# A change to a kernel

A Trainium2 kernel in raw Bass. Each change is traced through the code before it is run; then its result is given, and at the end why.

## The kernel

This version passes the check below. Parts that the changes do not touch are left out, as marked.

~~~python
from contextlib import ExitStack
import numpy as np
import concourse.bass as bass
from concourse import mybir
F = mybir.dt.float32
FR = mybir.dt.float32r
ALU = mybir.AluOpType
ACT = mybir.ActivationFunctionType
AX = mybir.AxisListType
NT, NC, D = 32, 8, 256
NG = 3 * NC
EPS = 1e-5
# ... lines 13 to 21 left out
def plan():
# ... lines 23 to 30 left out
    def tail(g, last, nxt, fill):
        fill = list(fill)
        ahead = front(nxt) if nxt is not None else []
        def on_():
            if ahead:
                o.extend(ahead.pop(0))
        def more():
            if fill:
                o.extend(fill.pop(0))
        on_()
        if g is not None:
            o.append(("atl", g, 1))
        on_()
        if g is not None:
            o.extend([("wo", g, 1), ("ln1", g, 1)])
        on_()
        if g is not None:
            o.extend([("ln1n", g, 1), ("ln1g", g, 1)])
        if last is not None:
            o.extend([("fin", last, 0), ("fin", last, 1)])
            if last // NC == 2 and last % NC:
                o.append(("fm", last - 1, 1))
# ... lines 53 to 56 left out
        if last is not None:
            o.append(("ln2", last))
        more()
        on_()
        if g is not None:
            o.extend([("ht", g, 0), ("ht", g, 1)])
        on_()
        if last is not None:
            o.append(("ln2n", last))
        if nxt is not None:
            o.extend([("kt", nxt, 0), ("kt", nxt, 1)])
        while fill:
            more()
    def second_norm(g, t):
        if g // NC < 2:
            steps = {2: [("ln2g", g, 0), ("ln2g", g, 1)]}
        else:
            steps = {0: [("xl", g), ("fxg", g, 0)], 1: [("fx", g, 0)], 2: [("fxg", g, 1), ("fx", g, 1), ("xst", g)],
                     4: [("fln", g)], 5: [("fn", g, 0), ("fn", g, 1)], 7: [("fm", g, 0)]}
# ... lines 76 to 127 stand in the diff
        return ([piece(l, "w1", 0) + piece(l, "w1", 2), piece(l, "w1", 1) + piece(l, "w2", 0)],
                [piece(l, "w1", 3) + piece(l, "w2", 1), piece(l, "w2", 2), piece(l, "w2", 3)])
    o.extend([("consts",), ("pin", 0), ("wmod", 0), ("silu",), ("cst2",)])
    o.extend([("pst", 0), ("mod", 0), ("pn", 0), ("pm", 0)])
    weights(0, "wq")
    o.extend([("xt", 0, 0), ("xt", 0, 1), ("rows", 0)])
    weights(0, "wk")
    o.append(("rowv", 0))
    weights(0, "wv")
    o.extend([("xb", 0), ("wmod", 1), ("wmod", 2), ("pin", 1), ("cin",)])
    tail(None, None, 0, [[("pst", 1), ("pn", 1), ("mod", 1)], [("pm", 1), ("mod", 2)], piece(0, "wo", 0)])
    for g in range(NG):
        l, c = divmod(g, NC)
        nxt = g + 1 if g + 1 < NG else None
# ... lines 142 to 151 left out
        if g == 0:
            ahead[3] += [("rows", 1), ("rowv", 1)]
        if c == NC - 1 and l < 2:
            ahead = [piece(l + 1, nm, 0) for nm in ("wq", "wk", "wv")]
            later = [piece(l + 1, "wo", 0)]
        if c == NC - 1 and l == 2:
            ahead = [piece(3, "wqkv", p) for p in range(3)]
        if c == 1 and l == 1:
            later[1] += [("rows", 2), ("rowv", 2)]
        if l == 1 and c in (2, 3):
            ahead = [[("mod2", 3 * c - 4, h)] for h in (0, 1)]
        units(g, g - 1 if g else None, g - 2 if g > 1 else None, nxt, ahead)
# ... lines 164 to 177 stand in the diff
              10: [("fm", g - 1, 0), ("fm", g - 1, 1)], 12: [("fxg", g, 0)], 13: [("fx", g, 0)], 14: [("fxg", g, 1)],
              15: [("fx", g, 1), ("xst", g)], 17: [("fln", g)], 18: [("fn", g, 0)], 19: [("fn", g, 1)], 20: [("fm", g, 0), ("fm", g, 1)]}
    for l in range(2):
        o.append(("table", l))
        attention(o, l, behind, early)
        if l == 0:
            o.append(("rowsB", 1))
        hidden(o, l)
        behind = {1: [("fe", 0, NC - 1, 0), ("fe", 0, NC - 1, 1)]}
    o.append(("end",))
    return o
ROUND = {
    "PE": [("bx", None, 3), ("bs", 0, 0), ("bw", 1, -1), ("bt", 0, 1), ("bq", None, 2), ("bw", 2, -1), ("bs", 1, 0),
            ("bw", 3, -1), ("bm", 0, -1), ("bm", 1, -1), ("bkk", None, 2), ("bt", 1, 1), ("bw", 0, 0), ("bwo", None, -1),
            ("bv", None, 2)],
    "ACT": [("bxa", None, 3), ("bwa", 1, -1), ("bqt", None, 1), ("bqa", None, 2), ("bwa", 3, -1), ("se", 0, 0),
            ("bo", None, -1), ("se", 1, 0), ("bka", None, 2), ("bkt", None, 1), ("se", 3, 0), ("bl", None, 2), ("se", 2, 0),
            ("bva", None, 2)],
    "POOL": [("brot", 1, 1), ("bp", 0, 0), ("br0", 0, 2), ("bp", 1, 0), ("brot", 0, 2), ("bp", 2, 0), ("bp", 3, 0),
            ("br0", 1, 2), ("btab", None, 3)],
    "DVE": [("bkr", None, 1), ("bxl", None, 3), ("sx", 0, 0), ("bwv", 2, -1), ("bias", 0, 0), ("sx", 1, 0), ("rp", 0, 0),
            ("bqv", None, 2), ("bol", None, -1), ("bias", 1, 0), ("bkv", None, 2), ("bwv", 0, 0), ("rp", 1, 0),
            ("bwx", None, -1), ("bn", None, 2), ("rp", 2, 0), ("rp", 3, 0)],
    "SP": [("btin", None, 4)],
}
BANKS = {("bs", 0): (4, 0), ("bs", 1): (1, 2), "bx": 6, "bq": 5, "bkk": 3, "bv": 5,
         ("bt", 0): 1, ("bt", 1): 6, ("bw", 0): 4, ("bw", 1): 2, ("bw", 2): 6, ("bw", 3): 3, "bwo": 0}
def attention(o, l, behind, early):
    first, last = NT * l, NT * l + NT - 1
    beside, amid = {}, {}
    def add(u, *steps):
        beside.setdefault(u, []).extend(steps)
    def load(u, nm, *which, stage=1):
        for p in which:
            key = (3 + 2 * l + (nm in ("w1B", "w2B")), nm, p)
            add(u - stage, ("wstage", *key))
            if nm == "w2B":
                amid.setdefault((u, *("bkv", None)), []).append(("wload", *key))
            else:
                add(u, ("wload", *key))
    if l:
        load(first - 3, "wqkv", 0, 1, 2)
# ... lines 220 to 252 left out
        for hb in range(6):
# ... lines 254 to 265 left out
        for hb in range(6):
# ... lines 267 to 275 left out
        for hb in range(6):
# ... lines 277 to 309 left out
            if c:
                put(c + 1, "fxl")
EVENTS = {
    "cin": ["cin"], "silu": ["mod_x", "mod_s"], "mod": ["mod_pe", "mod_b"], "mod2": ["mod2"],
    "rows": ["om"], "pst": ["p_ag", "p_rs"], "pn": ["p_n"], "pm": ["p_m0", "p_m1"],
    "xt": ["xt_pe", "xt_hi", "xt_lo"], "xb": ["xb"], "proj": ["proj_pe", "proj"], "feat": ["feat_pe", "feat"],
    "vp": ["vp_pe", "vp"], "kt": ["kt_pe", "kt"], "scan": ["scan", "qz"], "den": ["den_pe", "den"], "rec": ["rec"],
# ... lines 317 to 323 stand in the diff
    "bqa": ["bq_a"], "bqv": ["bq_v"], "br0": ["br0"], "brot": ["brot"], "bkk": ["bk_pe"], "bka": ["bk_a"], "bkv": ["bk_s"], "bl": ["bl"],
    "bn": ["bk_n"], "bkr": ["bk_v"], "bv": ["bv_pe"], "bva": ["bv"], "bt": ["bt_pe"], "bqt": ["bt_q"], "bkt": ["bt_k"],
    "bs": ["bs_pe"], "sx": ["sm_x"], "bias": ["sm_v"], "se": ["sm_a"], "rp": ["rden"], "bp": ["bp"], "bw": ["bw_pe"], "bwa": ["bw_a"],
    "bwv": ["bw_v"], "bm": ["bm_pe"], "bo": ["bo_a"], "bol": ["bo_v"], "bwo": ["bwo_pe"], "bwx": ["bwo"],
    "fg": ["fg"], "fxb": ["fxb"], "fnn": ["fnn"], "ft": ["ft_pe"], "fth": ["ft_hi"], "ftl": ["ft_lo"], "fgate": ["fgate_pe"],
    "fgl": ["gelu"], "fup": ["fup_pe"], "fgg": ["fgg"], "frh": ["frh"], "flo": ["flo"], "fdn": ["fdn_pe"], "fe": ["fe"], "fo": ["fo"],
# ... lines 330 to 336 stand in the diff
    return out
def build(nc, ctx, ins, out):
    order = plan()
    count, nth = {}, {}
    staged = [tuple(key) for kind, *key in order if kind == "wstage"]
    assert staged == [tuple(key) for kind, *key in order if kind == "wload"]
    def lo_by_vector(*piece):
        return staged.index(piece) % 2 == 0
# ... lines 345 to 348 left out
    S = {ev: ctx.enter_context(nc.semaphore("s_" + ev)) for ev in count}
    def on(ev, *key):
        return S[ev], nth[(ev, *key)]
    def semaphore(name):
        return ctx.enter_context(nc.semaphore("s_" + name))
    def sb(name, shape, dt=F):
        return ctx.enter_context(nc.sbuf_tensor(name, shape, dt))
# ... lines 356 to 358 left out
    R = sb("R", [128, 6, 512], FR)
    G = sb("G", [128, 25, 512])
    VT = sb("VT", [128, 1600])
# ... lines 362 to 365 left out
    CST = sb("CST", [128, 5, 128])
# ... lines 367 to 376 left out
    PS = ctx.enter_context(nc.psum_tensor("PS", [128, 8, 512], F))
    V = VT[:, 0:1536].rearrange("p (t e) -> p t e", t=4)
# ... lines 379 to 381 left out
    IDN, BM, HM, CM, SG = (CST[:, i, :] for i in range(5))
# ... lines 383 to 386 left out
    def FK(m):
        return G[:, 6 + m, :]
# ... lines 389 to 392 left out
    def AW(n):
        return G[:, 12 + n % 4, :]
    def Z(g, i):
        return G[:, 16 + 2 * (g % 2) + i, :]
    def HF(n):
        return G[:, 20 + n % 2, :]
    def PB(i):
        return G[:, 22 + i, :]
    REC = G[:, 24, :]
    SILU = G[:, 16, :]
    def WM(j, k):
        return G[:, (12, 18, 20)[j] + k, :]
    def QS(i):
        return G[:, i, :]
    def SQB(i):
        return G[:, 2 + i, :]
    def T2(i):
        return G[:, 4 + i, :]
    def VB(u):
        return G[:, 6 + u % 4, :]
    def QT(u):
        return G[:, 10 + u % 2, :]
    def KT(u):
        return G[:, 12 + u % 3, :]
    def PR(q):
        return G[:, (15, 16, 17, 20)[q], :]
    def PT(q):
        return MOD[:, q - 2, 0:2 * D] if q > 1 else G[:, (21, 24)[q], :]
    def HZ(c, k):
        return G[:, (14 if c % 2 else 23) - k, :]
    def GG(n):
        return G[:, 6 + n % 3, :]
    def XO(c, i):
        return G[:, 9 + 2 * (c % 2) + i, :]
# ... lines 427 to 430 left out
    bank, held = {}, {}
    TAKES = {"xt": "xt_lo", "proj": "proj", "feat": "feat", "vp": "vp", "kt": "kt", "pairs": "mask", "den": "den",
             "wo": "wo", "ht": "ht_lo", "up": "relu",
             "bx": "bx_lo", "bq": "bq_v", "bkk": "bk_n", "bv": "bv", "bt": None, "bs": "sm_a", "bw": None,
             "bwo": "bwo",
             "ft": "ft_lo", "fgate": "gelu", "fup": "fgg"}
    ring, former, at = [4, 5, 6, 7], {}, 0
# ... lines 438 to 443 stand in the diff
            former[3] = ("att", *key)
        if kind == "bol":
# ... lines 446 to 456 stand in the diff
            else:
                b = fixed if q is None else fixed[q]
            place = (kind, *key) if q is None else (kind, *key, q)
            bank[place] = b
            held[place] = former.get(b)
            former[b] = (taken, key[0], 2 * key[1] + q) if kind == "bs" else (taken, key[0]) if kind == "bt" else (taken, *key)
    def P(kind, *key):
        return PS[:, bank[(kind, *key)], :]
    def given_back(kind, *key):
        return on(*held[(kind, *key)])
    def has_former(kind, *key):
        return held[(kind, *key)] is not None
# ... lines 469 to 472 left out
    s_rows = semaphore("rows")
# ... lines 474 to 485 left out
    STGN = {piece: s for s, piece in enumerate(staged)}
    def w_src(ph, nm, p):
        l = ph if ph < 3 else (ph - 3) // 2
        if nm in ("wq", "wk", "wv", "wo"):
# ... lines 490 to 510 left out
        for at, n, q, _ in w_src(ph, nm, p):
# ... lines 512 to 540 left out
    def bcast(ap, n):
        return ap.unsqueeze(1).broadcast_to([128, n, ap.shape[1]])
    def inner(ap, n):
        return ap.unsqueeze(2).broadcast_to([128, ap.shape[1], n])
    def pair(ap):
        return ap.rearrange("p (t d) -> p t d", t=2)
# ... lines 547 to 574 left out
    def hb_at(n):
        return divmod(n, 8)
    def fhb_at(n):
        lc, hb = divmod(n, 6)
# ... lines 579 to 583 left out
        if kind in ("pst", "ln1", "ln2", "fln", "frs"):
# ... lines 585 to 592 left out
    def tensor(e):
        def mm(o, l, r, start):
            return e.matmul(o, l, r, start=start, stop=True, skip_group_check=True)
# ... lines 596 to 603 left out
        def bank_free(*step):
            if has_former(*step):
                e.wait_ge(*given_back(*step))
# ... lines 607 to 609 left out
        def mod(j):
# ... lines 611 to 613 left out
            else:
                e.wait_ge(*on("mod_b", j - 1))
# ... lines 616 to 619 left out
        def xt(g, k):
# ... lines 621 to 626 left out
            p = P("xt", g, k)
# ... lines 628 to 630 left out
        def proj(g, i):
# ... lines 632 to 636 left out
            bank_free("proj", g, i)
# ... lines 638 to 641 left out
        def feat(g, i):
# ... lines 643 to 648 left out
            bank_free("feat", g, i)
            mm(P("feat", g, i), OM[:, l % 2, :], QF(i), True)
            mm(P("feat", g, i), HM, SQ(i), False).then_inc(S["feat_pe"], 1)
        def vp(g, i):
            if g % NC == 0:
                weights_ready(g // NC, "wv")
            bank_free("vp", g, i)
            p = P("vp", g, i)
# ... lines 657 to 660 left out
            t.then_inc(S["vp_pe"], 1)
        def kt(g, i):
            e.wait_ge(*on("feat", g, 3))
            bank_free("kt", g, i)
            p = P("kt", g, i)
            for j in range(2):
                for m in range(2):
                    t = tr(p[:, D * j + 128 * m:D * j + 128 * m + 128], FK(m)[:, 128 * (2 * i + j):128 * (2 * i + j) + 128])
# ... lines 669 to 681 stand in the diff
        def half_free(g, j):
            if j % 2 == 0:
                if g or j:
                    e.wait_ge(*on("att", *half_before(g, j // 2)))
        def inter(g, j):
            tile = 4 * g + j
            half_free(g, j)
            e.wait_ge(*on("sbd", *tile_before(g, j)))
            for m in range(2):
                mm(num(m, j), SBD[:, tile % 2, m, :], FQ(m, 0)[:, 128 * j:128 * j + 128], j % 2 == 0 and m == 0)
        def sums(g, t):
            j = t // 2
            tile = 4 * g + j
            if t % 4 == 0:
                if tile % 16 == 0:
# ... lines 697 to 709 stand in the diff
            if j % 2 == 0:
                e.wait_ge(*on("kt", g, j // 2))
                e.wait_ge(*on("vp", g, j // 2))
            if tile % 16:
                e.wait_ge(*on("sbd", *tile_before(g, j)))
            elif tile:
                e.wait_ge(*on("sbd", *divmod(tile - 2, 4)))
            for m in range(2):
                t = mm(PS[:, 2, 128 * m:128 * m + 128].rearrange("p (q a d) -> p q a d", q=4, a=2),
                       tile_of(QF, j)[:, 128 * m:128 * m + 128], V5[:, j, 4 * m:4 * m + 4, 0:3:2, :], tile % 16 == 0 and m == 0)
            t.then_inc(S["state_pe"], 1)
        def den(g, i):
            e.wait_ge(*on("qz", g, 1))
            bank_free("den", g, i)
            for m in range(2):
                t = mm(pair(P("den", g, i))[:, m, :], BM, SQ(m)[:, 256 * i:256 * i + 256], m == 0)
            t.then_inc(S["den_pe"], 1)
        def wo(g, i):
            e.wait_ge(*on("at_lo", g, i))
            if g % NC == 0:
                weights_ready(g // NC, "wo")
            bank_free("wo", g, i)
            p = P("wo", g, i)
            for j in range(2):
                for k in range(2):
                    t = mm3(p[:, D * j:D * j + D], turned(g % 2, k, 128 * (2 * i + j), 128),
                            [a[:, 256 * k:256 * k + 256] for a in wt("wo", 0, 512)], j == 0 and k == 0)
            t.then_inc(S["wo_pe"], 1)
        def ht(g, i):
            e.wait_ge(*on("ln1g", g, i))
            bank_free("ht", g, i)
            for k in range(2):
                for j in range(2):
                    t = tr(pair(P("ht", g, i))[:, k, 128 * j:128 * j + 128], Z(g, i)[:, D * j + 128 * k:D * j + 128 * k + 128])
            t.then_inc(S["ht_pe"], 1)
        def up(g, hb):
            if hb == 0:
                e.wait_ge(*on("ht_lo", g, 1))
            if g % NC == 0 and hb % 4 == 0:
                for p in (hb // 4, 2 + hb // 4):
                    for what in piece_ready(g // NC, "w1", p):
                        e.wait_ge(*what)
            bank_free("up", g, hb)
            for k in range(2):
                t = mm3(P("up", g, hb), wt("w1", 1024 * k + 128 * hb, 128), turned(g % 2, k, 0, 512), k == 0)
            t.then_inc(S["up_pe"], 1)
        def dn(g, hb):
            if hb == 0:
                if g:
# ... lines 759 to 764 stand in the diff
            e.wait_ge(*lo_event(g, hb))
            r = 2 * (n_hb(g, hb) % 3)
            for j in range(4):
                t = mm3(PS[:, j // 2, D * (j % 2):D * (j % 2) + D], (R[:, r, 128 * j:128 * j + 128], R[:, r + 1, 128 * j:128 * j + 128]),
                        wt("w2", 256 * hb, 256), hb == 0 and j % 2 == 0)
            t.then_inc(S["dn_pe"], 1)
        def bx(u):
# ... lines 772 to 778 left out
            bank_free("bx", u)
            for k in range(2):
                i = tr(P("bx", u)[:, 128 * k:128 * k + 128], X[:, t, 128 * k:128 * k + 128])
# ... lines 782 to 792 left out
        def bq(u):
            e.wait_ge(*on("bx_lo", u))
            third_ready(u, 0)
            bank_free("bq", u)
            qkv(P("bq", u), u, 0).then_inc(S["bq_pe"], 1)
        def bkk(u):
            third_ready(u, 1)
            bank_free("bkk", u)
            qkv(P("bkk", u), u, 512).then_inc(S["bk_pe"], 1)
        def bv(u):
            third_ready(u, 2)
            bank_free("bv", u)
            qkv(P("bv", u), u, 1024).then_inc(S["bv_pe"], 1)
        def bt(u, i):
            e.wait_ge(*(on("brot", u, i)))
# ... lines 808 to 812 left out
        def bs(u, n):
# ... lines 814 to 818 left out
            for i in range(2):
                hp = 128 * (2 * n + i)
                for kb in range(0 if u % 16 else 1, 2):
                    for par in range(2):
                        rows = slice(64 * par, 64 * par + 64)
# ... lines 824 to 907 left out
    def scalar(e):
# ... lines 909 to 916 left out
        def turn_hi(step, key, slot, pe, hi):
            return e.copy(TH[:, slot, key[-1], 0:512], P(step, *key)).then_inc(S[hi], 1)
        def xt(g, k):
            e.wait_ge(*on("xt_pe", g, k))
            if g > 1 and k == 0:
                e.wait_ge(*on("up_pe", g - 2, 7))
# ... lines 923 to 936 left out
        def feat(g, i):
# ... lines 938 to 947 left out
            else:
                af(FK(m), p, ACT.Exp, bias=BLN).then_inc(S["feat"], 1)
        def kt(g, i):
            e.wait_ge(*on("kt_pe", g, i))
            e.wait_ge(*on("feat_pe", g, 3))
            e.copy(QF(i), P("kt", g, i)).then_inc(S["kt"], 1)
# ... lines 954 to 958 left out
        def att(g, i):
            e.wait_ge(*on("att", g, i))
            if i == 0:
                e.wait_ge(*on("vp_pe", g, 1))
            e.copy(TH[:, g % 2, :, 256 * i:256 * i + 256], pair(REC)).then_inc(S["at_hi"], 1)
        def ht(g, i):
            e.wait_ge(*on("ht_pe", g, i))
            e.wait_ge(*on("wo_pe", g, 1))
            e.copy(TH[:, g % 2, :, 256 * i:256 * i + 256], pair(P("ht", g, i))).then_inc(S["ht_hi"], 1)
        def up(g, hb):
            n = n_hb(g, hb)
            e.wait_ge(*on("up_pe", g, hb))
# ... lines 971 to 976 stand in the diff
                e.wait_ge(*on("bv_pe", u - 4))
            if u % NT >= 3:
                e.wait_ge(*on("bx_lo", u - 3))
            if u == NT:
                e.wait_ge(*on("fup_pe", 0, NC - 2, 5))
            a = 1 + SUB * (u % 4)
            e.copy(TH[:, 0, :, a:a + 128], P("bx", u)[:, 0:256].rearrange("p (k n) -> p k n", k=2)).then_inc(S["bx_hi"], 1)
        def bqa(u):
# ... lines 985 to 987 left out
            e.copy(QS(0), P("bq", u))
            if u % NT:
                e.wait_ge(*on("brot", u - 1, 0))
            af(SQB(0), P("bq", u), ACT.Square).then_inc(S["bq_a"], 1)
        def bka(u):
            e.wait_ge(*on("bk_pe", u))
            if u % NT:
                e.wait_ge(*on("brot", u - 1, 1))
            af(SQB(1), P("bkk", u), ACT.Square).then_inc(S["bk_a"], 1)
        def bl(u):
# ... lines 998 to 1005 left out
            af(s[:, 48:64], s[:, 16:32], ACT.Copy, scale=3.0).then_inc(S["bl"], 1)
        def bva(u):
# ... lines 1008 to 1012 left out
            e.copy(VB(u), P("bv", u)).then_inc(S["bv"], 1)
        def bqt(u):
# ... lines 1015 to 1017 left out
            e.copy(QT(u), P("bt", u, 0)).then_inc(S["bt_q"], 1)
        def bkt(u):
# ... lines 1020 to 1022 left out
            e.copy(KT(u), P("bt", u, 1)).then_inc(S["bt_k"], 1)
        def se(u, q):
# ... lines 1025 to 1028 left out
            if u == 0 and q:
                e.wait_ge(*on("zdone", NG - 2, 1))
# ... lines 1031 to 1037 left out
        def bwa(u, q):
# ... lines 1039 to 1041 left out
            if u % 16:
                e.copy(PT(q), P("bw", u, q)).then_inc(S["bw_a"], 1)
            else:
                e.copy(pair(PT(q))[:, :, 128:256], pair(P("bw", u, q))[:, :, 128:256]).then_inc(S["bw_a"], 1)
        def bo(u):
# ... lines 1047 to 1049 left out
            e.copy(R[:, 2 * (u % 3), :], PS[:, 7, :]).then_inc(S["bo_a"], 1)
        def fth(l, c, k):
# ... lines 1052 to 1056 left out
            e.copy(TH[:, c % 2, k, 0:512], P("ft", l, c, k)).then_inc(S["ft_hi"], 1)
# ... lines 1058 to 1065 left out
        def frh(l, c, hb):
# ... lines 1067 to 1070 left out
            e.copy(R[:, 2 * (n % 3), :], GG(n)).then_inc(S["frh"], 1)
# ... lines 1072 to 1076 left out
    def vector(e):
# ... lines 1078 to 1084 left out
        def tt(o, a, b, op):
            return e.tensor_tensor(o, a, b, op)
# ... lines 1087 to 1145 left out
        def mod(j):
# ... lines 1147 to 1155 left out
            i.then_inc(S["mod_b"], 1)
        def mod2(k, h):
            r = MOD[:, :, D * k:D * k + D]
            sg, ab = pair(PB(0)), pair(PB(1))
            if h == 0:
                e.wait_ge(*(on("p_m0", NC - 1) if k == 2 else on("mod2", 2, 1)))
                ts(sg, r, 0.0, 2.0, ALU.is_ge, ALU.mult)
                stt(ab, r, -1.0, r, ALU.mult, ALU.max).then_inc(S["mod2"], 1)
            else:
# ... lines 1165 to 1167 left out
                stt(r, sg, -1.0, ab, ALU.add, ALU.mult).then_inc(S["mod2"], 1)
# ... lines 1169 to 1175 left out
        def pm(c):
            b = c // 4
            e.wait_ge(*on("mod_b", 0))
            e.wait_ge(*on("p_n", c))
            n = mark(tt(pair(PB(1)), pair(PB(1)), bcast(MOD[:, b, D:2 * D], 2), ALU.mult))
            e.wait_ge(own_v, n)
            tt(xpair(c, 1), pair(PB(1)), bcast(MOD[:, b, 0:D], 2), ALU.add).then_inc(S["p_m1"], 1)
# ... lines 1183 to 1186 left out
        def xt(g, k):
            turn_lo("xt", (g, k), g % 2, "xt_hi", "xt_lo")
        def ht(g, i):
            e.wait_ge(*on("ht_hi", g, i))
            cols = slice(256 * i, 256 * i + 256)
            tt(TL[:, g % 2, :, cols], pair(P("ht", g, i)), TH[:, g % 2, :, cols].bitcast(F), ALU.subtract).then_inc(S["ht_lo"], 1)
        def vp(g, i):
# ... lines 1194 to 1201 left out
            for j in range(2):
                t = tt(V5[:, 2 * i + j, :, 0:3:2, :], pair(P("vp", g, i))[:, j, :].rearrange("p (q a d) -> p q a d", q=8, a=2),
                       BB[:, l % 2, 0, :].rearrange("p (q a d) -> p q a d", q=8, a=2), ALU.add)
            t.then_inc(S["vp"], 1)
        def scan(g, m):
            e.wait_ge(*on("feat", g, 2 + m))
            if g % 4:
                e.wait_ge(*on("scan", g - 1, m))
            n = mark(e.tensor_tensor_scan(SQ(m), ONE.broadcast_to([128, 512]), FK(m), CAR[:, m:m + 1] if g % 4 else 0.0,
                                          ALU.mult, ALU.add))
            e.wait_ge(own_v, n)
            e.tensor_copy(CAR[:, m:m + 1], SQ(m)[:, 511:512]).then_inc(S["scan"], 1)
        def rec(g, i, q):
            if q == 0:
                e.wait_ge(*on("den", g, i))
            c = REC[:, 128 * q:128 * q + 128]
            e.reciprocal(c, c).then_inc(S["rec"], 1)
        def pairs(g, t):
            e.wait_ge(*on("pairs_pe", g, t))
# ... lines 1221 to 1228 stand in the diff
            e.wait_ge(*on("sums_pe", g, 4 * i + 3))
            tt(REC, PS[:, 3, :], REC, ALU.mult).then_inc(S["att"], 1)
        def atl(g, i):
            e.wait_ge(*on("at_hi", g, i))
            cols = slice(256 * i, 256 * i + 256)
            tt(TL[:, g % 2, :, cols], pair(REC), TH[:, g % 2, :, cols].bitcast(F), ALU.subtract).then_inc(S["at_lo"], 1)
        def state(g, j):
            new = (4 * g + j + 1) % 2
            e.wait_ge(*on("state_pe", g, j))
            tt(SBD[:, new, :, :], pair(PS[:, 2, 0:256]), bcast(BM, 2), ALU.mult).then_inc(S["sbd"], 1)
        def wo(g, i):
            e.wait_ge(*on("wo_pe", g, i))
            e.wait_ge(*on("xb", g))
            if g >= 2 and i == 0:
                e.wait_ge(*on("zdone", g - 2, 1))
            tt(pair(Z(g, i)), pair(P("wo", g, i)), xpair(g % NC, i), ALU.add).then_inc(S["wo"], 1)
        def ztiles(g):
            return [[tile_of(lambda i: Z(g, i), j)] for j in range(4)]
        def ln1(g, i):
            e.wait_ge(*on("wo", g, i))
            stats(ztiles(g)[2 * i:2 * i + 2], ln_slot("ln1", (g, i)), "ln1_ag")
        def ln1n(g, i):
# ... lines 1251 to 1263 stand in the diff
        def fin(g, i):
            e.wait_ge(*on("dn_pe", g, 7))
            e.wait_ge(*on("hb2", g))
            tt(Z(g, i), PS[:, i, :], Z(g, i), ALU.add).then_inc(S["fin"], 1)
        def ln2(g):
            e.wait_ge(*on("fin", g, 1))
            stats(ztiles(g), ln_slot("ln2", (g,)), "ln2_ag")
        def ln2n(g):
            e.wait_ge(*on("ln2_rs", g))
            scaled(ztiles(g), ztiles(g), mv("ln2", g)).then_inc(S["ln2n"], 1)
        def fln(g):
            e.wait_ge(*on("zdone", g, 1))
            stats([[tile_of(PB, j)] for j in range(4)], ln_slot("fln", (g,)), "fln_ag")
# ... lines 1277 to 1283 left out
        def fn(g, i):
            c, js = g % NC, (2 * i, 2 * i + 1)
            e.wait_ge(*on("fln_rs", g))
            scaled([[tile_of(PB, j)] for j in js], [[X[:, 4 * c + j, :]] for j in js], mv("fln", g)[2 * i:2 * i + 2]).then_inc(S["fn"], 1)
        def fm(g, i):
# ... lines 1289 to 1292 left out
            n = mark(tt(xpair(c, i), xpair(c, i), bcast(MOD[:, b, 4 * D:5 * D], 2), ALU.mult))
            e.wait_ge(own_v, n)
            tt(xpair(c, i), xpair(c, i), bcast(MOD[:, b, 3 * D:4 * D], 2), ALU.add).then_inc(S["fm1"], 1)
        def bxl(u):
            a = SUB * (u % 4)
            e.wait_ge(*on("bx_hi", u))
            tt(TL[:, 0, :, a + 1:a + 129], P("bx", u)[:, 0:256].rearrange("p (k n) -> p k n", k=2),
# ... lines 1300 to 1310 left out
        def bqv(u):
# ... lines 1312 to 1316 left out
            tt(heads(SQB(0)), heads(P("bq", u)), bcast(TB[:, u % 3, 0:64], 8), ALU.mult).then_inc(S["bq_v"], 1)
        def bkv(u):
# ... lines 1319 to 1322 left out
            tt(s[:, 0:16], s[:, 0:16], TINY.broadcast_to([128, 16]), ALU.max).then_inc(S["bk_s"], 1)
        def bn(u):
            s = SM[:, u % 4, :]
            y, t = s[:, 16:32], s[:, 32:48]
            e.wait_ge(*on("bl", u))
# ... lines 1328 to 1338 left out
            tt(heads(QS(1)), heads(P("bkk", u)), inner(s[:, 24:32], 64), ALU.mult).then_inc(S["bk_n"], 1)
        def bkr(u):
            e.wait_ge(*on("bk_n", u))
            e.wait_ge(*on("tab", u))
            tt(heads(SQB(1)), heads(QS(1)), bcast(TB[:, u % 3, 128:192], 8), ALU.mult).then_inc(S["bk_v"], 1)
# ... lines 1344 to 1354 left out
        def bias(u, n):
            s, h = SM[:, u % 4, :], 4 * n
            e.wait_ge(*on("sm_x", u, n))
            tt(s[:, 40 + h:44 + h], s[:, 32 + h:36 + h], s[:, h:h + 4], ALU.mult).then_inc(S["sm_v"], 1)
        def bwv(u, q):
# ... lines 1360 to 1364 left out
            else:
                e.tensor_copy(pair(PT(q))[:, :, 128:256], pair(P("bw", u, q))[:, :, 128:256]).then_inc(S["bw_v"], 1)
# ... lines 1367 to 1370 left out
        def bol(u):
            r = 2 * (u % 3)
            e.wait_ge(*on("bo_a", u))
            tt(R[:, r + 1, :], PS[:, 7, :], R[:, r, :].bitcast(F), ALU.subtract).then_inc(S["bo_v"], 1)
# ... lines 1375 to 1387 left out
        def fgg(l, c, hb):
# ... lines 1389 to 1391 left out
            stt(GG(n), P("fup", l, c, hb), BC[:, (l + 1) % 2, hb:hb + 1], GG(n), ALU.add, ALU.mult).then_inc(S["fgg"], 1)
        def flo(l, c, hb):
            n = n_fhb(l, c, hb)
            r = 2 * (n % 3)
            e.wait_ge(*on("frh", l, c, hb))
            tt(R[:, r + 1, :], GG(n), R[:, r, :].bitcast(F), ALU.subtract).then_inc(S["flo"], 1)
        def fe(l, c, i):
            e.wait_ge(*on("fdn_pe", l, c, 5))
# ... lines 1400 to 1406 stand in the diff
    def gpsimd(e):
        own = [0]
        def mark(i):
            own[0] += 1
            i.then_inc(own_p, 1)
            return own[0]
        def tt(o, a, b, op):
            return e.tensor_tensor(o, a, b, op)
        def cin():
            e.memset(ZR, 0.0).then_inc(S["cin"], 1)
        def rows(l):
# ... lines 1418 to 1421 left out
            tt(om, SG.rearrange("p (a f) -> p a f", f=8), bcast(OMT[:, l % 2, :], 16), ALU.mult).then_inc(S["om"], 1)
        def rowsB(l):
            b1 = BC[:, (l + 1) % 2, :]
            if l == 0:
                e.wait_ge(*on("relu", 2 * NC - 1, 7))
            else:
                e.wait_ge(*on("relu", NG - 1, 7))
            e.memset(b1, 0.0).then_inc(s_bz, 1)
        def wload(ph, nm, p):
# ... lines 1431 to 1434 left out
            for at, n, q, a in w_parts(ph, nm, p):
                i = tt(WL[0:q, at:at + n], st[0:q, a:a + n], WH[0:q, at:at + n].bitcast(F), ALU.subtract)
            i.then_inc(S["w_lop"], 1)
        def rsqrt(kind, key, ag, rs, tiles=4):
# ... lines 1439 to 1442 left out
            n = mark(e.tensor_scalar(r, var, EPS, 1.0, ALU.add, ALU.mult))
            e.wait_ge(own_p, n)
            tt(r, r, MHALF.broadcast_to([128, tiles]), ALU.pow).then_inc(S[rs], 1)
# ... lines 1446 to 1449 left out
        def pm(c):
            b = c // 4
            e.wait_ge(*on("mod_b", 0))
            e.wait_ge(*on("p_n", c))
            n = mark(tt(pair(PB(0)), pair(PB(0)), bcast(MOD[:, b, D:2 * D], 2), ALU.mult))
            e.wait_ge(own_p, n)
            tt(xpair(c, 0), pair(PB(0)), bcast(MOD[:, b, 0:D], 2), ALU.add).then_inc(S["p_m0"], 1)
        def xb(g):
# ... lines 1458 to 1460 left out
            for i in range(2):
                q = xpair(g % NC, i)
                t = tt(q, q, bcast(BB[:, l % 2, 1, :], 2), ALU.add)
            t.then_inc(S["xb"], 1)
        def scan(g, m):
            e.wait_ge(*on("scan", g, m))
            tt(SQ(m), SQ(m), FQ(m, 0), ALU.mult).then_inc(S["qz"], 1)
        def ln1(g, i):
            rsqrt("ln1", (g, i), "ln1_ag", "ln1_rs", 2)
        def gain(q, a, b):
            n = mark(tt(q, q, bcast(a, 2), ALU.mult))
            e.wait_ge(own_p, n)
            return tt(q, q, bcast(b, 2), ALU.add)
        def ln1g(g, i):
            L = g // NC % 2
            e.wait_ge(*on("ln1n", g, i))
            gain(pair(Z(g, i)), BB[:, L, 2, :], BB[:, L, 3, :]).then_inc(S["ln1g"], 1)
        def hb2(g):
            e.wait_ge(*on("ht_pe", g, 1))
# ... lines 1480 to 1486 stand in the diff
            r = 2 * (n % 3)
            e.wait_ge(*on("rh", g, hb))
            tt(R[:, r + 1, :], HF(n), R[:, r, :].bitcast(F), ALU.subtract).then_inc(S["lo_p"], 1)
        def ln2(g):
            rsqrt("ln2", (g,), "ln2_ag", "ln2_rs")
        def ln2g(g, i):
            L = g // NC % 2
            q = pair(Z(g, i))
            e.wait_ge(*on("ln2n", g))
            n = mark(tt(q, q, bcast(BB[:, L, 4, :], 2), ALU.mult))
            e.wait_ge(own_p, n)
            tt(xpair(g % NC, i), q, bcast(BB[:, L, 5, :], 2), ALU.add).then_inc(S["zdone"], 1)
        def fxg(g, i):
            L = g // NC % 2
            e.wait_ge(*on("ln2n", g))
            gain(pair(Z(g, i)), BB[:, L, 4, :], BB[:, L, 5, :]).then_inc(S["fxg"], 1)
        def fx(g, i):
            b = g % NC // 4
            q, o = pair(Z(g, i)), pair(PB(i))
            e.wait_ge(*on("fxg", g, i))
            e.wait_ge(*on("mod2", 5, 1))
            n = mark(tt(q, q, bcast(MOD[:, b, 2 * D:3 * D], 2), ALU.mult))
# ... lines 1509 to 1511 left out
        def fln(g):
            rsqrt("fln", (g,), "fln_ag", "fln_rs")
        def frs(l, c):
# ... lines 1515 to 1517 left out
            n = mark(e.tensor_scalar(a[:, 56:60], var, EPS, 1.0, ALU.add, ALU.mult))
            e.wait_ge(own_p, n)
            tt(a[:, 56:60], a[:, 56:60], MHALF.broadcast_to([128, 4]), ALU.pow).then_inc(S["frs"], 1)
        def fm(g, i):
# ... lines 1522 to 1526 left out
        def btab(u):
# ... lines 1528 to 1531 left out
            tt(t, t, QSB[:, u // NT, :], ALU.mult).then_inc(S["tab"], 1)
        def br0(u, i):
# ... lines 1534 to 1536 left out
            tt(o[:, :, 0:32], q[:, :, 32:64], bcast(TB[:, u % 3, T0 + 64:T0 + 96], 8), ALU.mult)
            tt(o[:, :, 32:64], q[:, :, 0:32], bcast(TB[:, u % 3, T0 + 96:T0 + 128], 8), ALU.mult).then_inc(S["br0"], 1)
        def brot(u, i):
            e.wait_ge(*(on("bk_v", u) if i else on("bq_v", u)))
            e.wait_ge(*on("br0", u, i))
            tt(QS(i), SQB(i), T2(i), ALU.add).then_inc(S["brot"], 1)
        def bp(u, q):
            s, h, a0 = SM[:, u % 4, :], 4 * (q // 2) + q % 2, 0 if u % 16 else 128
            p = pair(PR(q))[:, :, a0:256]
            e.wait_ge(*on("rden", u, q))
            tt(p, p, s[:, 56 + h:59 + h:2].unsqueeze(2).broadcast_to([128, 2, 256 - a0]), ALU.mult).then_inc(S["bp"], 1)
        def fg(l, c, k):
# ... lines 1549 to 1553 left out
            n = mark(tt(q, q, bcast(BB[:, L, 0, 128 * k:128 * k + 128], 4), ALU.mult))
            e.wait_ge(own_p, n)
            tt(q, q, bcast(BB[:, L, 1, 128 * k:128 * k + 128], 4), ALU.add).then_inc(S["fg"], 1)
        def fxb(l, c):
            e.wait_ge(*on("fnn", l, c, 1))
            for i in range(2):
                t = tt(xpair(c, i), xpair(c, i), bcast(BB[:, (l + 1) % 2, 2, :], 2), ALU.add)
            t.then_inc(S["fxb"], 1)
        def fo(l, c, i):
            b, q, o = c // 4, xpair(c, i), pair(XO(c, i))
            e.wait_ge(*on("fe", l, c, i))
            n = mark(tt(q, q, bcast(MOD[:, b, 5 * D:6 * D], 2), ALU.mult))
            e.wait_ge(s_xo[c % 2], 32 * (c // 2 + 1))
# ... lines 1567 to 1573 stand in the diff
            for b in range(2):
                e.dma_start(CT[:, 2 * b:2 * b + 2], ins["L0_c"][b].rearrange("(k p) -> p k", p=128),
                            allow_slow_non_contiguous=True).then_inc(s_c, 16)
            e.dma_start(COL[:, :], ins["k_col"]).then_inc(s_const[1], 16)
        def cst2():
            e.dma_start(CST[:, 0:1, :], ins["k_cst"][:, 0:1, :]).then_inc(s_const[0], 16)
            e.dma_start(CST[:, 1:5, :], ins["k_cst"][:, 1:5, :]).then_inc(s_const[2], 16)
        def wmod(j):
# ... lines 1582 to 1590 left out
        def pin(c):
# ... lines 1592 to 1594 left out
            for i in range(2):
                e.dma_start(pair(PB(i)), x_d[4 * c + 2 * i:4 * c + 2 * i + 2].rearrange("t p d -> p t d")).then_inc(s_xin, 16)
        def rows(l):
            if l == 2:
                e.wait_ge(*on("relu", NC - 1, 7))
# ... lines 1600 to 1611 left out
        def rowv(l):
# ... lines 1613 to 1616 left out
            for i, nb in enumerate(("bv", "bo", "ln1_g", "ln1_b", "ln2_g", "ln2_b", "bf2")):
                e.dma_start(BB[:, l % 2, i, :], ins["L0_attn_" + nb][l:l + 1, :].broadcast_to([128, D])).then_inc(s_rowv, 16)
        def rowsB(l):
# ... lines 1620 to 1623 left out
            e.wait_ge(*(on("zdone", NG - 1, 1) if l else on("zdone", 2 * NC - 1, 1)))
            if l == 0:
                e.wait_ge(*on("sums_pe", NG - 1, 7))
                e.wait_ge(*on("state_pe", NG - 1, 2))
            for i, nm in enumerate(("q", "k")):
                v = ins[f"L0_ffn_{nm}_scale"][l:l + 1, :]
                for a, b, n in ((0, 0, 64), (64, 32, 32), (96, 0, 32)):
                    e.dma_start(QSB[:, l, 128 * i + a:128 * i + a + n], v[:, b:b + n].broadcast_to([128, n])).then_inc(s, 16)
            for i, nm in enumerate(("ln_g", "ln_b", "b2")):
                e.dma_start(BB[:, L, i, :], ins["L0_ffn_" + nm][l:l + 1, :].broadcast_to([128, D])).then_inc(s, 16)
# ... lines 1634 to 1651 left out
        def xl(g):
# ... lines 1653 to 1658 left out
            for i in range(2):
                e.dma_start(pair(PB(i)), x_d[4 * c + 2 * i:4 * c + 2 * i + 2].rearrange("t p d -> p t d")).then_inc(s_xin, 16)
        def xst(g):
            c = g % NC
            for i in range(2):
                e.wait_ge(*on("zdone", g, i))
                e.dma_start(xp_d[4 * c + 2 * i:4 * c + 2 * i + 2].rearrange("t p d -> p t d"), pair(PB(i))).then_inc(s_xp, 16)
        def btin(u):
            if u < 3:
                e.wait_ge(*on("sums_pe", NG - 1, 7))
            else:
                e.wait_ge(*on("brot", u - 3, 0))
                e.wait_ge(*on("brot", u - 3, 1))
# ... lines 1672 to 1677 left out
        def fs(l, c):
            if c == 0 and l == 0:
                e.wait_ge(s_zrow, 64)
                e.wait_ge(*on("fn", NG - 1, 1))
# ... lines 1682 to 1694 left out
        def fxl(l, c):
# ... lines 1696 to 1699 left out
            for i in range(2):
                e.dma_start(pair(XO(c, i)), xp_d[4 * c + 2 * i:4 * c + 2 * i + 2].rearrange("t p d -> p t d")).then_inc(s_xo[c % 2], 16)
        def fos(l, c, i):
            e.wait_ge(*on("fo", l, c, i))
            e.dma_start(out_d[4 * c + 2 * i:4 * c + 2 * i + 2].rearrange("t p d -> p t d"), pair(XO(c, i))).then_inc(s_out[c % 2], 16)
# ... lines 1705 to 1735 left out
def constants():
# ... lines 1737 to 1742 left out
    odd = (i // 16) % 2 == 1
    col = np.stack([np.full(128, ln, f), np.where(odd, f(NEG), ln), np.where(odd, ln, f(NEG)), np.full(128, -0.5, f),
                    np.ones(128, f), np.full(128, 1e-6, f), np.full(128, 1e-24, f)], axis=1).astype(f)
    before = np.where(i[None, :] >= i[:, None], 0.0, NEG).astype(f)
    same = np.where(i[None, :] <= i[:, None], 0.0, NEG).astype(f)
    mask = np.concatenate([before, same], axis=1)
# ... lines 1749 to 1776 left out
~~~

## The check

Each version is built for the chip and then run in the instruction-level simulator with its race detector on. The run must end, and the outputs must be finite and agree with the reference within bounds. A version can fail by a data race, a semaphore race, a deadlock, NaN or inf, wrong values, a read of memory that it has not written, or a refusal by the build. The simulator fills memory that was never written with NaN and refuses most reads of bytes that still belong to an earlier tile.

## Change 1, to the kernel above

~~~diff
--- before.py
+++ after.py
@@ -76,52 +76,50 @@
         o.extend(steps.get(t, []))
     def units(g, ffn, last, nxt, fill):
         fill = list(fill)
-        pieces = []
+        first, second = [None] * 8, [None] * 8
         if ffn is not None:
-            pieces = [("up", ffn, 0), ("up", ffn, 1), ("up", ffn, 2)]
-            for hb in range(3, 8):
-                pieces += [("dn", ffn, hb - 3), ("up", ffn, hb)]
-            pieces += [("dn", ffn, 5), ("dn", ffn, 6), ("dn", ffn, 7)]
-        def piece():
-            if pieces:
-                o.append(pieces.pop(0))
-        def weigh(t):
+            first = [("up", ffn, 0)] + [("dn", ffn, t) for t in range(7)]
+            second = [("up", ffn, t + 1) for t in range(7)] + [("dn", ffn, 7)]
+        for t in range(8):
             j = t // 2
+            o.append(("pairs", g, t))
+            if t > 1 and ffn is not None and t % 2 == 0:
+                o.append(("upl", ffn, t))
+            if ffn is not None and 0 < t and t % 2:
+                o.append(("upl", ffn, t))
+            if t and ffn is not None:
+                o.append(first[t])
+            if t == 7 and nxt is not None:
+                o.extend([("xt", nxt, 0), ("xt", nxt, 1), ("xb", nxt)])
+            if t % 2 == 0 and (4 * g + j) % 16 != 15:
+                o.append(("state", g, j))
             if t % 2 == 0 and (4 * g + j) % 16:
                 o.append(("inter", g, j))
-            o.append(("sums", g, t))
-            if t % 4 == 3:
-                o.append(("att", g, t // 4))
-        for t in range(8):
-            o.append(("pairs", g, t))
-            if t == 7 and nxt is not None:
-                o.extend([("xt", nxt, 0), ("xt", nxt, 1), ("xb", nxt)])
-            piece()
+            if t == 0 and ffn is not None:
+                o.extend([first[0], ("upl", ffn, 0)])
             if t in (1, 5):
                 o.append(("den", g, t // 4))
             if t == 5:
                 o.append(("atl", g, 0))
-            if t % 2 == 0 and (4 * g + t // 2) % 16 != 15:
-                o.append(("state", g, t // 2))
             if t == 6:
                 o.extend([("wo", g, 0), ("ln1", g, 0)])
             if t == 7:
                 o.extend([("ln1n", g, 0), ("ln1g", g, 0)])
             if t in (2, 3, 6, 7):
                 o.extend([("rec", g, t // 4, 2 * (t % 2)), ("rec", g, t // 4, 2 * (t % 2) + 1)])
-            piece()
-            if t:
-                weigh(t - 1)
             if last is not None:
                 second_norm(last, t)
             if t == 5 and ffn is not None:
                 o.append(("hb2", ffn))
+            if second[t]:
+                o.append(second[t])
+            o.append(("sums", g, t))
+            if t % 4 == 3:
+                o.append(("att", g, t // 4))
             if t % 2 and fill:
                 o.extend(fill.pop(0))
         while fill:
             o.extend(fill.pop(0))
-        o.extend(pieces)
-        weigh(7)
     def piece(*key):
         return [("wstage", *key), ("wload", *key)]
     def hidden_weights(l):
@@ -164,14 +162,14 @@
         if nxt is not None:
             tail(g, g - 1 if g else None, nxt, later)
     g = NG - 1
-    up, dn = [("up", g, hb) for hb in range(8)], [("dn", g, hb) for hb in range(8)]
+    up, dn = [[("up", g, hb), ("upl", g, hb)] for hb in range(8)], [("dn", g, hb) for hb in range(8)]
     early = [("bx", 0), ("bxa", 0), ("bxl", 0), ("atl", g, 1), ("rowsB", 0), ("btin", 0), ("btin", 1), ("btin", 2), ("xl", g - 1),
              ("wo", g, 1), ("ln1", g, 1), *piece(3, "wqkv", 3), ("bq", 0), ("bqa", 0), ("ht", g, 0), ("ln1n", g, 1), ("ln1g", g, 1),
              ("bkk", 0), ("bka", 0), ("fin", g - 1, 0), ("fin", g - 1, 1), ("fm", g - 2, 1), ("bx", 1), ("bxa", 1), ("ht", g, 1),
              ("wstage", 3, "wqkv", 4), ("wstage", 3, "wqkv", 5),
-             ("ln2", g - 1), ("btab", 0), up[0], ("bqv", 0), ("bxl", 1), up[1], ("bkv", 0), ("ln2n", g - 1),
-             ("br0", 0, 0), ("brot", 0, 0), up[2], ("bl", 0), dn[0], ("fxg", g - 1, 0), ("bn", 0), up[3], dn[1], ("br0", 0, 1), ("bkr", 0),
-             up[4], dn[2], ("brot", 0, 1), ("fx", g - 1, 0), up[5], dn[3], ("hb2", g), up[6], dn[4], up[7], ("fxg", g - 1, 1), ("fx", g - 1, 1),
+             ("ln2", g - 1), ("btab", 0), *up[0], ("bqv", 0), ("bxl", 1), *up[1], ("bkv", 0), ("ln2n", g - 1),
+             ("br0", 0, 0), ("brot", 0, 0), *up[2], ("bl", 0), dn[0], ("fxg", g - 1, 0), ("bn", 0), *up[3], dn[1], ("br0", 0, 1), ("bkr", 0),
+             *up[4], dn[2], ("brot", 0, 1), ("fx", g - 1, 0), *up[5], dn[3], ("hb2", g), *up[6], dn[4], *up[7], ("fxg", g - 1, 1), ("fx", g - 1, 1),
              ("xst", g - 1), dn[5], ("wload", 3, "wqkv", 4), ("wload", 3, "wqkv", 5), dn[6], dn[7], ("fin", g, 0), ("fin", g, 1)]
     o.extend(early)
     behind = {5: [("ln2", g)], 6: [("ln2n", g)], 7: [("fln", g - 1)], 8: [("fn", g - 1, 0)], 9: [("fn", g - 1, 1), ("xl", g)],
@@ -317,7 +315,7 @@
     "pairs": ["pairs_pe", "mask"], "sums": ["sums_pe"], "att": ["att", "at_hi"], "atl": ["at_lo"],
     "state": ["state_pe", "sbd"], "wo": ["wo_pe", "wo"],
     "ln1": ["ln1_ag", "ln1_rs"], "ln1n": ["ln1n"], "ln1g": ["ln1g"], "ht": ["ht_pe", "ht_hi", "ht_lo"], "hb2": ["hb2"],
-    "up": ["up_pe", "relu", "rh"], "dn": ["dn_pe"], "fin": ["fin"], "ln2": ["ln2_ag", "ln2_rs"], "ln2n": ["ln2n"],
+    "up": ["up_pe", "relu", "rh"], "upl": [], "dn": ["dn_pe"], "fin": ["fin"], "ln2": ["ln2_ag", "ln2_rs"], "ln2n": ["ln2n"],
     "ln2g": ["zdone"], "fxg": ["fxg"], "fx": ["zdone"], "fln": ["fln_ag", "fln_rs"], "fn": ["fn"],
     "fst": ["fst"], "frs": ["frs"],
     "bx": ["bx_pe"], "bxa": ["bx_hi"], "bxl": ["bx_lo"], "btab": ["tab"], "bq": ["bq_pe"],
@@ -330,7 +328,7 @@
 }
 def events_of(kind, key):
     out = list(EVENTS.get(kind, ()))
-    if kind == "up":
+    if kind == "upl":
         out.append("lo_v" if low_half_on_vector(key[1]) else "lo_p")
     if kind == "fm":
         out.append("fm1" if key[1] else "fm0")
@@ -438,6 +436,8 @@
     for kind, *key in order:
         if kind == "fin":
             former[key[1]] = ("fin", *key)
+        if kind == "mod":
+            former[0] = former[1] = ("mod_b", *key)
         if kind == "state" and (4 * key[0] + key[1]) % 16 != 15:
             former[2] = ("sbd", *key)
         if kind == "att":
@@ -446,11 +446,18 @@
             former[7] = ("bo_v", *key)
         if kind == "fe":
             former[2 * (key[1] % 2) + key[2]] = ("fe", *key)
+        if (kind, *key) == ("bx", 0):
+            ring, at = [4, 7, 2], 0
         if kind not in TAKES:
             continue
         taken = TAKES[kind] or ("bt_" + "qk"[key[1]] if kind == "bt" else "bw_" + "va"[key[1] % 2])
         fixed = BANKS.get((kind, key[1]) if kind in ("bs", "bt", "bw") else kind)
-        for q in ((0, 1) if kind in ("pairs", "bs") else (None,)):
+        if kind == "pairs":
+            at += at % 2
+            spare = 4 + at % 4
+            fixed = (4, 5, 6, 7) if key[1] else (0, 1, spare, spare + 1)
+            at += 0 if key[1] else 2
+        for q in (range(4) if kind == "pairs" else (0, 1) if kind == "bs" else (None,)):
             if fixed is None:
                 b = ring[at % len(ring)]
                 at += 1
@@ -669,13 +676,13 @@
             t.then_inc(S["kt_pe"], 1)
         def pairs(g, t):
             j, cols = t // 2, slice(128 * (t // 2), 128 * (t // 2) + 128)
-            bank_free("pairs", g, t, 0)
-            bank_free("pairs", g, t, 1)
-            for m in range(2):
-                for q in range(2):
-                    s = 32 * (2 * (t % 2) + q)
-                    i = mm(pair(P("pairs", g, t, q))[:, m, :].rearrange("p (h i) -> p h i", h=2), FK(m)[s:s + 32, cols],
-                           G[s:s + 32, 3 * m + 1:3 * m + 3, cols], m == 0)
+            m = t % 2
+            for s in range(4):
+                bank_free("pairs", g, t, s)
+            for s in range(4):
+                rows = slice(32 * s, 32 * s + 32)
+                i = mm(P("pairs", g, t, s)[:, 0:256].rearrange("p (h i) -> p h i", h=2), FK(m)[rows, cols],
+                       G[rows, 3 * m + 1:3 * m + 3, cols], True)
             i.then_inc(S["pairs_pe"], 1)
         def num(m, j):
             return PS[:, 3, 256 * m + 128 * (j % 2):256 * m + 128 * (j % 2) + 128]
@@ -697,13 +704,12 @@
                     half_free(g, j)
                 e.wait_ge(*on("vp", g, j // 2))
             e.wait_ge(*on("mask", g, t))
-            for m in range(2):
-                for odd in range(2):
-                    for q in range(2):
-                        s = 2 * (t % 2) + q
-                        a, w = 256 * m + 128 * odd, 48 * (4 * m + s) + 16 * odd
-                        i = mm(num(m, j)[32 * s:32 * s + 32, :], V[:, j, w:w + 32], AW(2 * t + q)[:, a:a + 128],
-                               tile % 16 == 0 and m == 0 and odd == 0)
+            m = t % 2
+            for odd in range(2):
+                for s in range(4):
+                    a, w = 256 * (s % 2) + 128 * odd, 48 * (4 * m + s) + 16 * odd
+                    i = mm(num(m, j)[32 * s:32 * s + 32, :], V[:, j, w:w + 32], AW(2 * t + s // 2)[:, a:a + 128],
+                           tile % 16 == 0 and m == 0 and odd == 0)
             i.then_inc(S["sums_pe"], 1)
         def state(g, j):
             tile = 4 * g + j
@@ -759,6 +765,8 @@
                     e.wait_ge(*on("fin", g - 1, 1))
                 else:
                     e.wait_ge(*on("mod_b", 2))
+                if g + 1 < NG:
+                    e.wait_ge(*on("mask", g + 1, 0))
             if g % NC == 0 and hb % 2 == 0:
                 for what in piece_ready(g // NC, "w2", hb // 2):
                     e.wait_ge(*what)
@@ -971,6 +979,10 @@
             if n >= 2:
                 e.wait_ge(*lo_event(*hb_at(n - 2)))
             af(HF(n), P("up", g, hb), ACT.Relu, bias=BC[:, g // NC % 2, 4 + hb:5 + hb]).then_inc(S["relu"], 1)
+            if n >= 3:
+                e.wait_ge(*on("dn_pe", *hb_at(n - 3)))
+            e.wait_ge(*on("relu", g, hb))
+            e.copy(R[:, 2 * (n % 3), :], HF(n)).then_inc(S["rh"], 1)
         def bxa(u):
             e.wait_ge(*on("bx_pe", u))
             if u % NT >= 4:
@@ -1221,8 +1233,10 @@
             if 8 * g + t >= 2:
                 e.wait_ge(*on("sums_pe", *divmod(8 * g + t - 2, 8)))
             for q in range(2):
-                i = tt(AW(2 * t + q).rearrange("p (z i) -> p z i", z=4), P("pairs", g, t, q).rearrange("p (z i) -> p z i", z=4),
-                       bcast(CM, 4), ALU.mult)
+                b = bank[("pairs", g, t, 2 * q)]
+                i = tt(AW(2 * t + q).rearrange("p (b h i) -> p b h i", b=2, h=2),
+                       PS[:, b:b + 2, 0:256].rearrange("p b (h i) -> p b h i", h=2),
+                       bcast(CM, 2).unsqueeze(1).broadcast_to([128, 2, 2, 128]), ALU.mult)
             i.then_inc(S["mask"], 1)
         def att(g, i):
             e.wait_ge(*on("rec", g, i, 3))
@@ -1251,13 +1265,9 @@
             e.wait_ge(*on("ln1_rs", g, i))
             z = ztiles(g)[2 * i:2 * i + 2]
             scaled(z, z, mv("ln1", g, i)).then_inc(S["ln1n"], 1)
-        def up(g, hb):
+        def upl(g, hb):
             n = n_hb(g, hb)
             r = 2 * (n % 3)
-            e.wait_ge(*on("relu", g, hb))
-            if n >= 3:
-                e.wait_ge(*on("dn_pe", *hb_at(n - 3)))
-            e.tensor_copy(R[:, r, :], HF(n)).then_inc(S["rh"], 1)
             if low_half_on_vector(hb):
                 e.wait_ge(*on("rh", g, hb))
                 tt(R[:, r + 1, :], HF(n), R[:, r, :].bitcast(F), ALU.subtract).then_inc(S["lo_v"], 1)
@@ -1400,7 +1410,7 @@
             e.wait_ge(*on("fxb", l, c))
             tt(xpair(c, i), pair(PS[:, 2 * (c % 2) + i, :]), xpair(c, i), ALU.add).then_inc(S["fe"], 1)
         walk({"consts": consts, "wload": wload, "silu": silu, "mod": mod, "mod2": mod2, "pst": pst, "pn": pn, "pm": pm, "xt": xt,
-              "ht": ht, "vp": vp, "scan": scan, "rec": rec, "pairs": pairs, "att": att, "atl": atl, "state": state, "wo": wo, "ln1": ln1, "ln1n": ln1n, "up": up,
+              "ht": ht, "vp": vp, "scan": scan, "rec": rec, "pairs": pairs, "att": att, "atl": atl, "state": state, "wo": wo, "ln1": ln1, "ln1n": ln1n, "upl": upl,
               "fin": fin, "ln2": ln2, "ln2n": ln2n, "fln": fln, "fn": fn, "fm": fm, "bxl": bxl, "bqv": bqv, "bkv": bkv, "bn": bn,
               "bkr": bkr, "sx": sx, "bias": bias, "bwv": bwv, "rp": rp, "bol": bol, "bwx": bwx, "fst": fst, "fnn": fnn, "ftl": ftl, "fgg": fgg,
               "flo": flo, "fe": fe})
@@ -1480,7 +1490,7 @@
             for i in range(2):
                 t = tt(pair(Z(g, i)), pair(Z(g, i)), bcast(BB[:, g // NC % 2, 6, :], 2), ALU.add)
             t.then_inc(S["hb2"], 1)
-        def up(g, hb):
+        def upl(g, hb):
             if low_half_on_vector(hb):
                 return
             n = n_hb(g, hb)
@@ -1567,7 +1577,7 @@
             e.wait_ge(own_p, n)
             tt(o, o, q, ALU.add).then_inc(S["fo"], 1)
         walk({"cin": cin, "rows": rows, "rowsB": rowsB, "wload": wload, "pst": pst, "pm": pm, "xb": xb, "scan": scan, "ln1": ln1,
-              "ln1g": ln1g, "hb2": hb2, "up": up, "ln2": ln2, "ln2g": ln2g, "fxg": fxg, "fx": fx, "fln": fln, "fm": fm, "btab": btab, "br0": br0, "brot": brot,
+              "ln1g": ln1g, "hb2": hb2, "upl": upl, "ln2": ln2, "ln2g": ln2g, "fxg": fxg, "fx": fx, "fln": fln, "fm": fm, "btab": btab, "br0": br0, "brot": brot,
               "bp": bp, "fg": fg, "frs": frs, "fxb": fxb, "fo": fo})
     def sync(e):
         def consts():
~~~

### Trace

1. Hunks in order.
- units(): reorders pairs, state, inter, up, dn, sums; adds "upl" steps.
- Tail of plan: each up is followed by its upl.
- EVENTS and events_of: lo_v/lo_p move from "up" to "upl"; "rh" stays on "up".
- Bank planner: former[0] and former[1] from mod_b; ring becomes [4, 7, 2] at ("bx", 0); pairs takes four banks.
- PE pairs and sums: heads regrouped as m = t % 2, s = 0..3.
- PE dn: new wait on mask(g+1, 0).
- ACT up: now also writes R[:, 2*(n%3)] and increments rh.
- DVE pairs: mask spans two banks. DVE up becomes upl, as does Pool's; the walk tables are renamed.

2. units() by hand.
- Trip 0: pairs 0, state, inter, up 0, upl 0, up 1, sums 0.
- Trip 1: pairs 1, upl 1, dn 0, den, up 2, sums 1.
- Trip 4: pairs 4, upl 4, dn 3, state, inter, up 5, sums 4.
- Trip 7: pairs 7, upl 7, dn 6, xt, dn 7, sums 7, att.

Each up 0..7, upl 0..7 and dn 0..7 appears once. dn(hb) comes in trip hb+1, or at the end of trip 7 for hb 7. Its lo_event comes from upl(hb), earlier in the order.

3. Can ACT and PE deadlock? ACT up(hb) waits for dn_pe of n-3. For hb = 5 (trip 4) that is dn 2 (trip 3), earlier on PE. It also waits for lo of n-2, which is upl 3 (trip 3). PE pairs(t) needs banks 4 to 7, including relu of up(t), issued in trip t-1. dn(g,0) waits on mask(g+1, 0), whose pairs step precedes it in units(g+1). xt(nxt) on ACT waits for up_pe(ffn, 7), which is trip 6, and xt is trip 7. No cycle appears in the printed lines.

4. Banks 0 and 1 for pairs(g, 0). They were last used by dn(g-2), whose fin is in the previous tail, so `former[key[1]] = ("fin", *key)` covers it. For g = 0, former is ("mod_b", 2). The next dn overwrites them only after `e.wait_ge(*on("mask", g + 1, 0))`. Both directions are ordered.

5. pairs operands. Four 32-row tiles write `P("pairs", g, t, s)`, four different banks, so two row tiles of one pairs step never share a bank; the Trainium skill's PSUM page names that collision. The mask reads `PS[:, b:b + 2, 0:256]`, with b = 0 and 4 or 6 for t = 0, and 4 and 6 for later t. The rounding `at += at % 2` keeps spare even, so each couple is adjacent. Three free dimensions occur in the vp tensor_tensor too, and only one input is in PSUM. The values line up: s = 2q+b lands at column 256*(s%2)+128*h of AW(2t+q), which sums reads as AW(2t + s // 2). V is indexed with 4*m+s. Consistent.

6. sums start flags. With tile % 16 == 0, t = 0 gives m = 0, and odd = 0 starts all four quadrants s = 0..3 of bank 3. At t = 1 the m = 1 columns find clear bits and overwrite, then odd = 1 accumulates. For j = 1, inter has no start and finds clear columns. At j = 2 inter starts bank 3 again only after att(g, 0), by half_free. Correct.

7. SBD with state before inter. DVE state(tile) writes slot (tile+1) % 2, last read by inter(tile-1). It waits for state_pe(tile), a matmul issued after that inter, and matmuls complete in program order. Ordered.

8. The moved rh copy. ACT waits `on("dn_pe", *hb_at(n - 3))` before writing R, and waits for relu before reading HF. upl dropped its dn_pe wait, but it waits for rh, which follows that wait, so R[r+1] is covered as well. HF reuse waits for the lo event, itself after rh. Closed by the rh wait.

9. The ring change: `if (kind, *key) == ("bx", 0): ring, at = [4, 7, 2], 0`. In `early` this gives wo(g,1) bank 4, ht 0 bank 7, ht 1 bank 2, up 0 bank 4, up 1 bank 7, up 2 bank 2. Bank 2's former is ("sbd", NG-1, 2), the last state, so its first reuse is ordered. bx sits in 6, bq in 5 and bkk in 3, away from the ring. Every up's relu reaches PE through dn's lo wait before attention begins.

10. Who else draws from the ring later? The planner loop is printed whole, counting its hunks, and it contains no second assignment to ring. BANKS holds only bs, bx, bq, bkk, bv, bt, bw and bwo. Therefore ft, fgate and fup, all in TAKES, have fixed = None and take [4, 7, 2] through both hidden() phases. Before the change they took [4, 5, 6, 7].

11. Does bank 2 belong to something else there? fe reads `PS[:, 2 * (c % 2) + i, :]` after `on("fdn_pe", l, c, 5)`. For odd c the fdn accumulators are therefore banks 2 and 3, bank 2 live from fdn(c, 0) to fe(c, 0). Bank 2 becomes known to the planner only at the fe step, so nothing in former guards it while the accumulation is open.

12. Trips for an odd c. The six hb each take fgate and fup, twelve ring draws over three banks, so four land in bank 2. GG and R have three slots (`n % 3`), so the gates cannot all run before the first fdn; gates and fdn must interleave. A gate or up matmul then lands in bank 2 while the fdn sum is there, with start wiping the bits and data replaced. ACT's gelu, or DVE's fgg `stt(GG(n), P("fup", l, c, hb), ...)`, reads bank 2 next. A following fdn of an earlier hb writes the same bank from PE. In the printed lines, lo data for the earlier hb depends on that hb's own frh and flo, not on the later gelu or fgg, so nothing shown orders the read with the write. The fdn and hidden() bodies are left out, so the exact interleaving is not visible.

13. Weighing. The units rewrite, regrouped heads and moved copy trace clean. The fault is bank 2 shared in the hidden phase between ring tiles and the odd-chunk accumulator. The sum is wrecked on every schedule, which would give wrong values. With the race detector on, the unordered PSUM access between PE's fdn and the ACT or DVE reader of bank 2 should be met first, before outputs are compared. The forecast is a data race, with wrong values as the alternative.

Verdict before the run: it fails with a data race (chance of passing: 6 in 100).

### Result

The version failed with a data race.

~~~text
PsumBankConflict: PSUM bank conflict (core 0): DVE READ(PS) and the earlier PE WRITE(PS) both use PSUM bank 2, partitions 0-31, and nothing orders them: the earlier instruction is PE instruction #11694 and engine DVE is only synchronized with PE instructions through #11688.
Prior Instruction I-15535 :  PE Matmult out=[dt.float32@PS_set+1280:[[4096, 128], [1, 256]]] in=[dt.float32r@WH_set+4096:[[6144, 128], [1, 256]], dt.float32r@R_set+640:[[3072, 128], [1, 128]]] start_tensor_calc=False stop_tensor_calc=True tile_size=(128, 128) tile_position=(0, 0) 
Current Instruction I-34348 : DVE TensorScalarPtr wait:S[s_gelu]>=9 out=[dt.float32@G_set+4096:[[12800, 128], [1, 512]]] in=[dt.float32@PS_set+1024:[[4096, 128], [1, 512]], dt.float32@BC_set+18:[[32, 128], [1, 1]], dt.float32@G_set+4096:[[12800, 128], [1, 512]]] op0=AluOpType.add reverse0=False op1=AluOpType.mult reverse1=False apply_transpose=False is_tensor_scalar_addr=False is_scalar_tensor_tensor=True is_tensor_tensor_scan=False negate_second_output=False  update:S[s_fgg]++1
~~~

## Trying a fix

Steps 10 to 12 found this. PS_set+1280 is fdn(0,1,0)'s second half of bank 2; PS_set+1024 is fgg(0,1,2)'s fup tile in that bank, with s_gelu>=9 and BC_set+18 giving c=1, hb=2. The hidden phases need ring [4, 5, 6, 7] back.

~~~diff
--- before.py
+++ after.py
@@ -449,4 +449,6 @@
         if (kind, *key) == ("bx", 0):
             ring, at = [4, 7, 2], 0
+        if kind == "ft":
+            ring = [4, 5, 6, 7]
         if kind not in TAKES:
             continue
~~~

From the first ft on, ft, fgate and fup draw banks 4 to 7 only, apart from fe's banks 0 to 3, while the early steps keep [4, 7, 2]. Each bank's former already names its last attention user, and at runs on. The order of banks may start elsewhere than in the passing kernel; a late hidden or second-attention fault could still show. Since the earlier phases ran to this point without an error, passing is likely. Chance of passing: 87 in 100.

The patched version failed with a data race.

~~~text
PsumBankConflict: PSUM bank conflict (core 0): PE WRITE(PS) and the earlier DVE READ(PS) both use PSUM bank 7, partitions 0-31, and nothing orders them: the earlier instruction is DVE instruction #3447 and engine PE is only synchronized with DVE instructions through #3446. Two engines may not access one 2048-byte PSUM bank within the same 32-partition quadrant at the same time, reads included and whether or not their bytes overlap (here partitions 0-127 on DVE and 0-63 on PE): the bank is one single-ported RAM per partition and the hardware does not arbitrate. On trn2 the NEFF runs to completion and NRT reports TRAINIUM_NC_ERROR_TYPE_PSUM_COLLISION (NRT_EXEC_COMPLETED_WITH_ERR, code 1004), a colliding read can return corrupted data and a colliding Activation or DVE write is mostly dropped; measured for every pairing of a PE write, an Activation read or write and a DVE read or write in one block, clean across quadrants and across banks. Order the two with a semaphore wait, or put them on different banks. (neuron-cc's scheduler fences such pairs, in a pass concourse does not run; Tile 
~~~

### A second try, on top of the first

The first fault is gone; the patch fell short by restoring the banks but not the ring's phase. The message, cut before its instruction lines, has PE write bank 7, partitions 0-63, with DVE read #3447 unordered. After ("bx", 0), wo, two ht and eight up make 11 draws. 11 % 4 = 3, so the first ft takes bank 7. In the passing kernel 24 groups of equal draws, a multiple of four, left ft at bank 4. Bank 7 holds attention's output, which bo and bol read; TAKES lacks its writer, so held guards none of those writes. Likely an early ft of chunk 0 stands before the last bm, whose 64-row write meets ftl's read; those lines are left out. The repair must restart at, too, beside the ring's own assignment.

~~~diff
--- before.py
+++ after.py
@@ -449,6 +449,6 @@
         if (kind, *key) == ("bx", 0):
             ring, at = [4, 7, 2], 0
-        if kind == "ft":
-            ring = [4, 5, 6, 7]
+        if kind == "ft" and len(ring) == 3:
+            ring, at = [4, 5, 6, 7], 0
         if kind not in TAKES:
             continue
~~~

From the first ft on, every ring tile falls in the bank that the passing kernel gave it: ft starts at banks 4 and 5, and bank 7 comes only with the fourth draw. Eight chunks of fourteen draws make 112, a multiple of four, so the second hidden phase starts likewise. The restart happens once, since the ring then has four banks. Remaining risk is a left-out line that relies on the changed early banks; it seems small. Chance of passing: 91 in 100.

The patched version passed the check.

The passing run confirms both cures in simulation, not on a chip: the short ring stays for the early steps, of the change only the use of that ring in the hidden phases is given up, and the patch adds no wait of its own. That an early ft precedes the last bm, and that all 24 groups draw equally, was guessed at left-out lines. Try 1's "Each bank's former already names its last attention user" is false if that guess holds: `former[7] = ("bo_v", *key)` then names an earlier bol. The patch cures by placement: the printed planner still does not record bm's writes.

## Why change 1 failed

For its bank, a ring tile's matmul waits only for the user that `former` names. The planner learns of fe's banks at "fe" and of bank 7 at "bol", when the accumulation is already over, so it makes none of the accumulation's matmuls wait for the reader of a ring tile placed there earlier. Before the change two things kept them apart: the ring `[4, 5, 6, 7]` never met banks 0 to 3, and its phase, by the tries' count, gave the first ft banks 4 and 5.

The second fault, as reported, came with the first try's list, and has its own rule: a ring's position is state as well as its list. A ring tile may enter bank 7 only where it is ordered with attention's writes and reads there; restoring the list without `at` moved the first ft into it, by the count, since the message is cut before its instructions.

The PSUM page of the Trainium skill settles the chip: a PE write and a VectorE read on one bank and quadrant at the same time raise PSUM_COLLISION and can return wrong data.

The trace in hindsight. The forecast was right. Step 10 decided it, and steps 11 and 12 name the accumulator, the reader and a "following fdn of an earlier hb" as writer, which is the reported pair. Step 9's draws recount correctly: 4, 7, 2, then ups from 4. The trace did not follow `at` beyond them. In the change as made, 11 draws over three banks give the first ft bank 2; bank 7 became its place only with the first try's list.

Step 13's "The sum is wrecked on every schedule" was not shown: hidden() and fdn are left out, and the message reports only an unordered read. Step 12's "so the gates cannot all run before the first fdn" does not follow from the slots: in the printed lines GG is last read by frh and flo, so three R slots and three GG slots together can hold all six hb. Step 6's claim about att leaned on the unprinted `half_before`; the passing run tests steps 2 to 8 only in the simulator. Step 4's "last used by dn(g-2)" misses g = 1: no dn has run by then, and `former` names mask(0, 0) for banks 0 and 1.

To carry over. When a planner's bank ring is changed for one phase, follow both its list and its position into every later phase that still draws from it, and compare its banks with accumulators addressed directly, which the planner records only at their release.
